# A change to a kernel

A Trainium2 kernel in raw Bass. Each change is traced through the code before it is run; then its result is given, and at the end why.

## The inputs

From the reference program:

~~~python
kernel_name = 'mk_vit_tower_cls_d4_tok_img256_r4_ffa447'
~~~

The reference program's inputs, by name, type and shape:

~~~text
x: float32 [2, 64, 128, 64]
cls_tok: float32 [1, 1, 64]
L0_tok_W: float32 [64, 1152]
L0_attn_x_mix: float32 [6, 64]
L0_attn_W_r: float32 [64, 64]
L0_attn_W_k: float32 [64, 64]
L0_attn_W_v: float32 [64, 64]
L0_attn_W_o: float32 [64, 64]
L0_attn_A_w: float32 [64, 64]
L0_attn_B_w: float32 [64, 64]
L0_attn_b_w: float32 [64]
L0_attn_A_a: float32 [64, 64]
L0_attn_B_a: float32 [64, 64]
L0_attn_b_a: float32 [64]
L0_attn_A_g: float32 [64, 128]
L0_attn_B_g: float32 [128, 64]
L0_attn_k_k: float32 [64]
L0_attn_k_a: float32 [64]
L0_attn_r_k: float32 [64]
L0_attn_gn_w: float32 [64]
L0_attn_gn_b: float32 [64]
L0_ffn_attention_mask: float32 [8, 1, 1, 1024]
L0_ffn_wr: float32 [64, 1]
L0_ffn_br: float32 [1]
L0_ffn_w1: float32 [64, 256]
L0_ffn_b1: float32 [256]
L0_ffn_w2: float32 [256, 64]
L0_ffn_b2: float32 [64]
L1_attn_Wq: float32 [64, 64]
L1_attn_bq: float32 [64]
L1_attn_Wk: float32 [64, 64]
L1_attn_bk: float32 [64]
L1_attn_Wv: float32 [64, 64]
L1_attn_bv: float32 [64]
L1_ffn_ln1_w: float32 [64]
L1_ffn_ln2_w: float32 [64]
L1_ffn_wq: float32 [64, 64]
L1_ffn_wk: float32 [32, 64]
L1_ffn_wv: float32 [32, 64]
L1_ffn_wo: float32 [64, 64]
L1_ffn_router_w: float32 [8, 64]
L1_ffn_w1: float32 [8, 170, 64]
L1_ffn_w2: float32 [8, 64, 170]
L1_ffn_w3: float32 [8, 170, 64]
L2_attn_w_qkv: float32 [192, 64]
L2_attn_w_proj: float32 [64, 64]
L2_attn_qn_w: float32 [2]
L2_attn_kn_w: float32 [2]
L2_ffn_router_w: float32 [32, 64]
L2_ffn_router_b: float32 [32]
L2_ffn_W1: float32 [32, 64, 16]
L2_ffn_b1: float32 [32, 16]
L2_ffn_W2: float32 [32, 16, 64]
L2_ffn_b2: float32 [32, 64]
L3_attn_wq: float32 [512, 65]
L3_attn_wv: float32 [512, 65]
L3_attn_wk: float32 [8, 64]
L3_attn_fanout_w: float32 [64, 65]
L3_attn_a2a: int32 [255]
L3_ffn_gate_w: float32 [64, 8]
L3_ffn_gate_b: float32 [8]
L3_ffn_w1: float32 [8, 64, 256]
L3_ffn_b1: float32 [8, 256]
L3_ffn_w2: float32 [8, 256, 64]
L3_ffn_b2: float32 [8, 64]
~~~

## The kernel

This version passes the check below. Parts that the changes do not touch are left out, as marked.

~~~python
from contextlib import ExitStack
import numpy as np
import concourse.bass as bass
from concourse import mybir
ALU = mybir.AluOpType
ACT = mybir.ActivationFunctionType
F32 = mybir.dt.float32
I32 = mybir.dt.int32
BF16 = mybir.dt.bfloat16
AX = mybir.AxisListType
B = 2
D = 64
SEQ = 1025
P = 114
NT = 9
T = B * NT
PADSEQ = P * NT
COLS = B * PADSEQ
# ... lines 19 to 24 stand in the diff
PATTERN = ("DAPDADADDPDADADA", "DAPDADAPDADADPDA", "DAPDADADDPDADADA", "DAPDADAPDADADPDA")
class Chain:
    def __init__(self, eng, sem):
        self.eng, self.sem, self.n = eng, sem, 0
    def __call__(self, ins):
        self.n += 1
        ins.then_inc(self.sem, 1)
        self.eng.wait_ge(self.sem, self.n)
def constants():
    c = {}
    ident = np.eye(128, dtype=np.float32)
    c["c_ident"] = ident
    c["c_ident2"] = np.concatenate([np.eye(64), np.eye(64)]).astype(np.float32)
    dft = np.zeros((4, 18, 4, 16), np.float64)
    for slot in range(18):
        f, imag = slot % 9, slot // 9
        ang = 2 * np.pi * f * np.arange(16) / 16
        for g in range(4):
            dft[g, slot, g] = (-np.sin(ang) if imag else np.cos(ang)) / 4.0
# ... lines 44 to 61 left out
    rm = np.ones((P, 1), np.float32)
    rm[P - 1] = 0.0
    c["c_rowmask"] = rm
    fold = np.zeros((128, 240), np.float32)
    fold[np.arange(128), 112 + np.arange(128) % 16] = 1.0
    c["c_fold"] = fold
    blk = np.arange(128)
    c["c_block16"] = ((blk[:, None] // 16) == (blk[None, :] // 16)).astype(np.float32)
    inv = 1.0 / 10000.0 ** (np.arange(0, 16, 2, dtype=np.float32) / 16)
    freqs = np.outer(np.arange(PADSEQ, dtype=np.float32), inv)
    cos, sin = np.cos(freqs), np.sin(freqs)
    rope = np.stack([np.concatenate([cos, cos], 1), np.concatenate([-sin, sin], 1)], 1)
    c["c_rope"] = np.ascontiguousarray(rope.reshape(NT, P, 2, 16).transpose(1, 2, 0, 3)).astype(np.float32)
    c["c_negmask"] = np.where(t > s, np.float32(-1e30), np.float32(0))
    e = np.arange(8)
    c["c_before8"] = np.tile((e[None, :] < e[:, None]).astype(np.float32).reshape(1, 8, 8), (P, 1, 1))
    c["c_causal"] = (t >= s).astype(np.float32)
    c["c_keep"] = np.triu(np.ones((128, 128), np.float32))
# ... lines 80 to 85 stand in the diff
    c["c_half"] = np.stack([half == 0, half == 1], 1).astype(np.float32)
    win = np.zeros((128, 2, 47), np.float32)
    for i in range(2):
        win[:64, i, 15] = 1.0 + i
        win[64:, i, 31] = 1.0 + i
    c["c_window"] = win
    maxed = np.array([[PATTERN[i][r % 16] != "A" for r in range(128)] for i in range(4)])
    own = ((np.arange(128)[:, None] // 64) == half[None, :])
    c["c_own"] = -np.stack([own & maxed[i][None, :] for i in range(4)], 1).astype(np.float32)
    c["c_sign"] = np.stack([maxed.T & (half == h)[:, None] for h in range(2)], 2).astype(np.float32)
    ex = np.zeros((96, 8 * 170), np.float32)
    for k in range(24):
# ... lines 98 to 100 left out
def bc(ap, n):
    return ap.unsqueeze(1).to_broadcast([ap.shape[0], n, ap.shape[1]])
def bcl(ap, w):
    return ap.unsqueeze(2).to_broadcast([ap.shape[0], ap.shape[1], w])
class Core:
    def __init__(self, nc, A, ctx):
        self.nc, self.A, self.ctx = nc, A, ctx
        self.ps = ctx.enter_context(nc.psum_tensor("ps", [128, 8, 512], F32))
        self.h = self.sb("h", [P, T, D])
        self.ident = self.sb("ident", [128, 128])
        self.written = nc.alloc_semaphore(name="out_written")
        self.sems = []
    def sb(self, name, shape, dt=F32, ctx=None):
        return (ctx or self.ctx).enter_context(self.nc.sbuf_tensor(name, shape, dt))
    def sem(self, name):
        self.sems.append(self.nc.alloc_semaphore(name=name))
        return self.sems[-1]
# ... lines 118 to 120 left out
            def _(pool):
                self.nc.clear_and_free_semaphores(self.sems)
        self.sems = []
def row(ap, n):
    return ap.unsqueeze(0).to_broadcast([n, ap.shape[0]])
def transposes(nc, K, src, rows, cols, done, free=None):
# ... lines 127 to 133 left out
def pair_transposes(nc, K, x, done):
    for u in range(T // 2):
        ins = nc.tensor.transpose(K.ps[:, u // 3, (u % 3) * P:(u % 3 + 1) * P],
                                  x[:, 2 * u:2 * u + 2, :].rearrange("p a b -> p (a b)"), K.ident[0:P, 0:P])
        if u % 3 == 2:
            ins.then_inc(done, 1)
def layernorm_dve(nc, dve, link, x, out, tmp, st, var_ready, std_ready, eps=1e-5):
# ... lines 141 to 146 left out
    nc.vector.tensor_scalar(st[:, 1, :], st[:, 1, :], 1.0 / w, eps, ALU.mult, ALU.add).then_inc(var_ready, 1)
    dve.wait_ge(std_ready, 1)
    link(nc.vector.reciprocal(st[:, 3, :], st[:, 2, :]))
    link(nc.vector.tensor_tensor(out, out, bcl(st[:, 3, :], w), ALU.mult))
def root_act(nc, act, st, var_ready, std_ready, n=1):
    act.wait_ge(var_ready, n)
    nc.scalar.activation(st[:, 2, :], st[:, 1, :], ACT.Sqrt).then_inc(std_ready, 1)
def stage_embed(nc, K, A):
    with ExitStack() as ctx:
        sb = lambda n, s: K.sb("em_" + n, s, ctx=ctx)
        sem = lambda n: K.sem("em_" + n)
# ... lines 158 to 162 left out
        XT = sb("XT", [128, COLS])
# ... lines 164 to 166 left out
        emb_ps, emb_sb, tr_ps, edge_ok = sem("emb_ps"), sem("emb_sb"), sem("tr_ps"), sem("edge_ok")
        h_ok = sem("h_ok")
        ps = K.ps
        x = A["x"]
        with nc.Block() as block:
            @block.sync
            def _(sp):
                W = A["L0_tok_W"].rearrange("(a g) (s c) -> g s a c", g=4, c=64)
# ... lines 175 to 187 left out
            def _(act):
                for i in range(2):
                    act.wait_ge(wc_ps, i + 1)
                    nc.scalar.copy(Wc[:, :, 32 * i:32 * i + 32].rearrange("p l o -> p o l"),
                                   ps[:, 2 + i, :].rearrange("p (o l) -> p o l", l=16)).then_inc(wc_sb, 1)
                for g in range(NG):
                    act.wait_ge(tr_ps, g + 1)
                    nc.scalar.copy(K.h[:, 3 * g:3 * g + 3, :].rearrange("p a b -> p (a b)"),
                                   ps[0:P, g % 3, 0:192]).then_inc(h_ok, 1)
# ... lines 197 to 213 left out
            def _(pe):
# ... lines 215 to 227 left out
                for b in range(2):
                    pe.wait_ge(x_in[b], 32)
                    pe.wait_ge(pad_ok, b + 1)
                    for l in range(16):
                        for half in range(2):
                            rows = slice(64 * half, 64 * half + 64)
# ... lines 234 to 251 left out
        sb = lambda n, s: K.sb("rw_" + n, s, ctx=outer)
        TM = sb("TM", [P, T, 384])
        pre = dict(rows=sb("rows", [P, 5, 64]), rel=sb("rel", [P, 2, P]), sums=sb("sums", [P, 2]),
                   mask4=sb("mask4", [P, 4, P]), half=sb("half", [P, 8, 64]),
                   scaled_in=K.sem("rw_scaled_in"), chunks_in=K.sem("rw_chunks_in"))
# ... lines 257 to 268 left out
def rwkv_projections(nc, K, A, TM, pre):
    with ExitStack() as ctx:
        sb = lambda n, s: K.sb("rp_" + n, s, ctx=ctx)
        sem = lambda n: K.sem("rp_" + n)
        ps, ident = K.ps, K.ident
        x2 = sb("x2", [P, T, 128])
        tmp = sb("tmp", [P, T, 64])
        st = sb("st", [P, 4, T])
# ... lines 277 to 284 left out
        chain, var_ready, std_ready, x_ready, x_twice = (sem("chain"), sem("var"), sem("std"), sem("x"), sem("x_twice"))
        tr_ps, s_top, s_bot = sem("tr_ps"), sem("s_top"), sem("s_bottom")
# ... lines 287 to 290 left out
        with nc.Block() as block:
            @block.sync
            def _(sp):
                for half in range(2):
                    rows = slice(64 * half, 64 * half + 64)
# ... lines 296 to 310 left out
            def _(pool):
                nc.gpsimd.memset(BB[:], 0.0).then_inc(z_ok, 1)
                pool.wait_ge(z_ok, 1)
                nc.gpsimd.memset(S[64:128, :, 0:1], 0.0).then_inc(z_ok, 1)
                pool.wait_ge(z_ok, 2)
                pool.wait_ge(x_ready, 1)
                nc.gpsimd.tensor_copy(x2[:, :, 64:128], x2[:, :, 0:64]).then_inc(x_twice, 1)
# ... lines 318 to 390 left out
        sb = lambda n, s: K.sb("rs_" + n, s, ctx=ctx)
        sem = lambda n: K.sem("rs_" + n)
        ps, ident = K.ps, K.ident
        rows, rel, sums, c_in = pre["rows"], pre["rel"], pre["sums"], pre["scaled_in"]
        Bt, Kt = BK[:, :, 0], BK[:, :, 1]
        kk = sb("kk", [P, T, 64])
        tmp = sb("tmp", [P, T, 64])
# ... lines 398 to 405 left out
        st = sb("st", [P, 4, T])
        lm = sb("lm", [128, NT, 2])
        chain, achain = sem("chain"), sem("achain")
        w_bias, a_bias, gated, nsq, nroot, cum_ps = (sem("w_bias"), sem("a_bias"), sem("gated"), sem("nsq"),
                                                     sem("nroot"), sem("cum_ps"))
        e_ok, scaled, tr_ps, tr_sb, lm_ps = sem("exps"), sem("scaled"), sem("tr_ps"), sem("tr_sb"), sem("lm_ps")
# ... lines 412 to 447 left out
            def _(pool):
                pool.wait_ge(c_in, 112)
                nc.gpsimd.tensor_tensor(TM[:, :, A_], TM[:, :, A_], bc(rows[:, 1], T), ALU.add).then_inc(a_bias, 1)
                pool.wait_ge(scaled, 1)
                nc.gpsimd.tensor_copy(KK2[:, :, 1], KK).then_inc(kk_twice, 1)
# ... lines 453 to 498 left out
        sb = lambda n, s: K.sb("rc_" + n, s, ctx=ctx)
        ps, ident = K.ps, K.ident
        sem = lambda n: K.sem("rc_" + n)
        M4 = sb("M4", [P, T, 4, P])
        XF = sb("XF", [P, T, P])
        mask4, half, c_in = pre["mask4"], pre["half"], pre["chunks_in"]
# ... lines 505 to 614 left out
                def _(act):
                    for n in range(N):
                        act.wait_ge(t1_ps, n + 1)
                        if n >= GRPS:
                            act.wait_ge(dx_ps, n - GRPS + 1)
                        h = slice(0, P) if n < LAST else HIGH
                        nc.scalar.copy(flat(T1[h, n % GRPS]), ps[h, n % 4, 0:128]).then_inc(t1_sb, 1)
# ... lines 622 to 764 left out
        sb = lambda n, s: K.sb("ro_" + n, s, ctx=ctx)
        sem = lambda n: K.sem("ro_" + n)
        ps = K.ps
        tmp = sb("tmp", [P, T, 64])
        on = sb("on", [P, T, 64])
        st = sb("st", [P, 4, T])
# ... lines 771 to 774 left out
        c_in, chain, var_ready, std_ready = sem("c_in"), sem("chain"), sem("var"), sem("std")
        o_ok, tr_ps, tr_sb, y_ps = sem("o_ok"), sem("tr_ps"), sem("tr_sb"), sem("y_ps")
        with nc.Block() as block:
            @block.sync
            def _(sp):
                sp.dma_start(gn[:, 0, :], row(A["L0_attn_gn_w"], P)).then_inc(c_in, 16)
                sp.dma_start(gn[:, 1, :], row(A["L0_attn_gn_b"], P)).then_inc(c_in, 16)
                sp.wait_ge(z_ok, 1)
                for k in range(2):
                    sp.dma_start(Wo2[64 * k:64 * k + 64, 64 * k:64 * k + 64], A["L0_attn_W_o"]).then_inc(c_in, 16)
            @block.gpsimd
            def _(pool):
                nc.gpsimd.memset(Wo2[:], 0.0).then_inc(z_ok, 1)
# ... lines 788 to 803 left out
            def _(act):
                root_act(nc, act, st[:], var_ready, std_ready)
                for q in range(3):
                    act.wait_ge(tr_ps, q + 1)
                    nc.scalar.copy(OT[:, q], ps[:, q, 0:GRP]).then_inc(tr_sb, 1)
            @block.tensor
            def _(pe):
                pe.wait_ge(o_ok, 1)
                pair_transposes(nc, K, on, tr_ps)
                pe.wait_ge(c_in, 64)
                for q in range(3):
                    pe.wait_ge(tr_sb, q + 1)
                    for k in range(3):
                        ins = nc.tensor.matmul(ps[0:P, 3 + q, 128 * k:128 * k + 128], OT[:, q, k * P:(k + 1) * P],
                                               Wo2[:], start=True, stop=True)
                    ins.then_inc(y_ps, 1)
def stage_depths(nc, K, A):
# ... lines 821 to 823 left out
    PAIRS = T // 2
    with ExitStack() as ctx:
        sb = lambda n, s: K.sb("md_" + n, s, ctx=ctx)
        sem = lambda n: K.sem("md_" + n)
        ps = K.ps
        xn, tmp, st = sb("xn", [P, T, 64]), sb("tmp", [P, T, 64]), sb("st", [P, 4, T])
        wr = sb("wr", [P, 64])
        br = sb("br", [P, 1])
        before = sb("before", [P, P])
        w1, w2 = sb("w1", [128, 256]), sb("w2", [128, 2, 64])
        b1, b2 = sb("b1", [128, 2]), sb("b2", [128, 1])
# ... lines 835 to 840 left out
        XT = sb("XT", [128, PAIRS * P])
        HT = sb("HT", [128, 2, 2, PAIRS * P])
        YT = sb("YT", [128, PAIRS * P])
        c_in, chain, var_ready, std_ready = sem("c_in"), sem("chain"), sem("var"), sem("std")
        x_ok, w_ok, tr_ps, tr_sb, row_ps, row_sb = (sem("x_ok"), sem("w_ok"), sem("tr_ps"), sem("tr_sb"),
                                                    sem("row_ps"), sem("row_sb"))
# ... lines 847 to 989 left out
    H = 8
    with ExitStack() as ctx:
        sb = lambda n, s: K.sb("la_" + n, s, ctx=ctx)
        sem = lambda n: K.sem("la_" + n)
        ps = K.ps
        xn, tmp, st = sb("xn", [P, T, 64]), sb("tmp", [P, T, 64]), sb("st", [P, 4, T])
        Win = sb("Win", [64, 3, 64])
        WT = sb("WT", [65, 192])
        XT = sb("XT", [65, COLS])
        XE = sb("XE", [65, B, 128])
# ... lines 1000 to 1017 left out
        c_in, chain, var_ready, std_ready = sem("c_in"), sem("chain"), sem("var"), sem("std")
        x_ok, wt_ps, wt_sb, tr_ps, tr_sb = sem("x_ok"), sem("wt_ps"), sem("wt_sb"), sem("tr_ps"), sem("tr_sb")
# ... lines 1020 to 1025 left out
        qd_ok, qe_ok, q_ok, stored, loaded = sem("qd_ok"), sem("qe_ok"), sem("q_ok"), sem("stored"), sem("loaded")
# ... lines 1027 to 1241 left out
def rms_dve(nc, dve, link, x, out, tmp, st, wrow, var_ready, std_ready, eps=1e-6):
# ... lines 1243 to 1249 left out
def stage_gqa(nc, K, A):
    with ExitStack() as ctx:
        x2 = K.sb("gq_x", [P, T, 64], ctx=ctx)
        W = ExpertWeights(K, ctx)
        gqa_attention(nc, K, A, x2, W)
        moe_top2(nc, K, A, x2, W)
class ExpertWeights:
    NE, FF = 8, 170
    HID = NE * FF
    NCH = -(-HID // 128)
    def __init__(self, K, ctx):
        self.rows = [min(128, self.HID - 128 * c) for c in range(self.NCH)]
        HID, NCH = self.HID, self.NCH
# ... lines 1263 to 1267 left out
    def inputs(self, K, ctx):
        HID, NCH = self.HID, self.NCH
# ... lines 1270 to 1295 left out
        sb = lambda n, s, dt=F32: K.sb("ga_" + n, s, dt, ctx=ctx)
        sem = lambda n: K.sem("ga_" + n)
        ps = K.ps
        xh, tmp, st, st2 = sb("xh", [P, T, 64]), sb("tmp", [P, T, 64]), sb("st", [P, 4, T]), sb("st2", [P, 4, T])
# ... lines 1300 to 1303 left out
        XT = sb("XT", [128, 3, GRP])
# ... lines 1305 to 1310 left out
        c_in, chain, var_ready, std_ready = sem("c_in"), sem("chain"), sem("var"), sem("std")
        x_ok, wt_ps, wt_sb, tr_ps, tr_sb = sem("x_ok"), sem("wt_ps"), sem("wt_sb"), sem("tr_ps"), sem("tr_sb")
# ... lines 1313 to 1441 left out
        sb = lambda n, s, dt=F32: K.sb("gm_" + n, s, dt, ctx=ctx)
        sem = lambda n: K.sem("gm_" + n)
        ps = K.ps
# ... lines 1445 to 1450 left out
        c_in, z_ok, chain, s_ps, max_ok, aug_ok, t_ps, t_act, t_dve = (
            sem("c_in"), sem("zeros"), sem("chain"), sem("s_ps"), sem("max_ok"), sem("aug_ok"), sem("t_ps"),
            sem("t_act"), sem("t_dve"))
# ... lines 1454 to 1466 left out
            def _(sp):
                sp.dma_start(neg[:], A["c_negmask"]).then_inc(c_in, 16)
# ... lines 1469 to 1591 left out
        sb = lambda n, s, dt=F32: K.sb("gt_" + n, s, dt, ctx=ctx)
        sem = lambda n: K.sem("gt_" + n)
        ps = K.ps
# ... lines 1595 to 1601 left out
        tr_ps, tr_sb, o_ps, chain = sem("tr_ps"), sem("tr_sb"), sem("o_ps"), sem("chain")
        with nc.Block() as block:
            @block.gpsimd
            def _(pool):
                for n, (b, c, j, hp) in enumerate(units):
                    if j >= 3 * c:
                        pool.wait_ge(exp_ok, n + 1)
                        d = PT[:, n % 4, :, 0:P]
                        nc.gpsimd.affine_select(out=d, in_=d, compare_op=ALU.is_ge, fill=0.0, base=0,
                                                pattern=[[0, 2], [1, P]], channel_multiplier=-1).then_inc(mask_ok, 1)
# ... lines 1612 to 1698 left out
    NE, HID, NCH, rows = W.NE, W.HID, W.NCH, W.rows
    KW = 96
    with ExitStack() as ctx:
        sb = lambda n, s, dt=F32: K.sb("mt_" + n, s, dt, ctx=ctx)
        sem = lambda n: K.sem("mt_" + n)
        ps = K.ps
        xf, tmp, st = sb("xf", [P, T, 128]), sb("tmp", [P, T, 64]), sb("st", [P, 4, T])
# ... lines 1706 to 1711 left out
        lg, lt = sb("lg", [P, T, NE]), sb("lt", [P, T, NE])
        lp = sb("lp", [P, T, KW], BF16)
        WT = sb("WT", [KW, COLS], BF16)
        s1 = sb("s1", [P, 4, T])
# ... lines 1716 to 1732 left out
            def _(sp):
                sp.dma_start(lnw[:], row(A["L1_ffn_ln2_w"], P)).then_inc(c_in, 16)
                sp.dma_start(before8[:], A["c_before8"]).then_inc(c_in, 16)
                sp.dma_start(exf[:], A["c_expand"]).then_inc(c_in, 16)
            @block.gpsimd
            def _(pool):
                link = Chain(pool, pch)
                link(nc.gpsimd.memset(lp[:], 0.0))
                pool.wait_ge(c_in, 48)
                link(nc.gpsimd.tensor_copy(ex[:], exf[:]))
# ... lines 1743 to 1818 left out
                def out(g):
                    act.wait_ge(dn_ps, (g + 1) * NCH)
                    if g >= 2:
                        act.wait_ge(bk_ps, g - 1)
                    nc.scalar.copy(OT[:, g % 2], ps[:, 6, 0:GRP]).then_inc(dn_sb, 1)
# ... lines 1824 to 1851 left out
                def down(n):
                    g, c = n // NCH, n % NCH
                    r = rows[c]
                    pe.wait_ge(hid_ok, n + 1)
                    if c == 0 and g:
                        pe.wait_ge(dn_sb, g)
                    half = 64 * (n % 2)
                    nc.tensor.matmul(ps[half:half + 64, 6, 0:GRP], w2T[0:r, c], H[0:r, n % 4], start=(c < 2),
                                     stop=(c >= NCH - 2)).then_inc(dn_ps, 1)
# ... lines 1861 to 1928 left out
            def _(sp):
                sp.dma_start(W3[:], A["L2_attn_w_qkv"].rearrange("(a o) d -> o a d", a=3)).then_inc(c_in, 16)
                sp.dma_start(wp[:], A["L2_attn_w_proj"]).then_inc(c_in, 16)
                sp.dma_start(qkw[:, 0], row(A["L2_attn_qn_w"], 128)).then_inc(c_in, 16)
                sp.dma_start(qkw[:, 1], row(A["L2_attn_kn_w"], 128)).then_inc(c_in, 16)
            @block.gpsimd
            def _(pool):
                nc.gpsimd.memset(zero[:], 0.0).then_inc(zero_ok, 1)
                nc.gpsimd.memset(V1[:], 1.0).then_inc(ones_ok, 1)
# ... lines 1938 to 2099 left out
            def _(sp):
                sp.dma_start(keep[:], A["c_keep"]).then_inc(c_in, 16)
# ... lines 2102 to 2254 left out
def pairs_project(nc, K, A, Yt, YL, wpT):
    with ExitStack() as ctx:
# ... lines 2257 to 2262 left out
        with nc.Block() as block:
# ... lines 2264 to 2283 left out
            def _(act):
                for g in range(4):
                    act.wait_ge(yt_ps, g + 1)
                    nc.scalar.copy(YT[:, g // 2, 512 * (g % 2):512 * (g % 2) + 512], ps[0:64, g, :]).then_inc(yt_sb, 1)
            @block.vector
            def _(dve):
                nc.vector.memset(YT[:, :, SEQ:PADSEQ], 0.0).then_inc(last_sb, 1)
                dve.wait_ge(last_ps, 1)
                nc.vector.tensor_copy(YT[:, :, SEQ - 1], ps[0:64, 4, 0:2]).then_inc(last_sb, 1)
                for g in range(NG):
                    dve.wait_ge(o_ps, g + 1)
                    hh = K.h[:, 3 * g:3 * g + 3, :].rearrange("p a b -> p (a b)")
                    nc.vector.tensor_tensor(hh, ps[0:P, (5 + g) % 8, 0:192], hh, ALU.add)
def routed(nc, K, A, pre, E, FF, names, capacity):
    BIG = 1e30
    HID = E * FF
    NCH = HID // 128
    rw, rb, w1n, b1n, w2n, b2n = names
    XR = 96
    RING = 8
    with ExitStack() as ctx:
# ... lines 2305 to 2307 left out
        xo, tmp, st = sb("xo", [P, T, XR]), sb("tmp", [P, T, 64]), sb("st", [P, 4, T])
        rwT = sb("rwT", [64, E])
        rin = sb("rin", [E, 64]) if not capacity else None
        rbias = sb("rbias", [P, E])
        first = sb("first", [P, E])
        W1 = sb("W1", [XR, HID])
        W2 = sb("W2", [128, NCH, 64])
        b2 = sb("b2", [XR, 64])
        eye = sb("eye", [XR, E])
        XT = sb("XT", [XR, COLS])
        lg, key = sb("lg", [P, T, E]), sb("key", [P, T, E])
        s1 = sb("s1", [P, 4, T])
# ... lines 2320 to 2322 left out
        c_in, wz_ok, chain, var_ready, std_ready = sem("c_in"), sem("wz_ok"), sem("chain"), sem("var"), sem("std")
        x_ok, tr_ps, tr_sb, w1_ok, rw_ps, rw_sb = (sem("x_ok"), sem("tr_ps"), sem("tr_sb"), sem("w1_ok"),
                                                   sem("rw_ps"), sem("rw_sb"))
        lg_ps, one_ok, xo_ps, xo_sb, z_ok = sem("lg_ps"), sem("one_ok"), sem("xo_ps"), sem("xo_sb"), sem("zeros")
        up_ps, re_act, re_dve, dn_ps, dn_sb, bk_ps, bk_ok = (sem("up_ps"), sem("re_act"), sem("re_dve"), sem("dn_ps"),
                                                             sem("dn_sb"), sem("bk_ps"), sem("bk_ok"))
        if capacity:
            tri, onesP = sb("tri", [P, P]), sb("onesP", [P, P])
            rmask, pos = sb("rmask", [P, 1]), sb("pos", [P, T, E])
            run = sb("run", [P, T, E])
            yy, mk, cst = sb("yy", [P, 2, 192]), sb("mk", [P, 2, 192], mybir.dt.uint32), sb("cst", [P, 3, 192])
            e_ok, le_ok, oh_ok, cum_ps = sem("e_ok"), sem("le_ok"), sem("oh_ok"), sem("cum_ps")
        N = NG * NCH
        n_in = 9 if not capacity else 11
        with nc.Block() as block:
# ... lines 2338 to 2357 left out
            def _(pool):
                nc.gpsimd.memset(xo[:, :, 64:XR], 0.0).then_inc(z_ok, 1)
                pool.wait_ge(z_ok, 1)
                nc.gpsimd.memset(W1[64:XR], 0.0).then_inc(z_ok, 1)
                pool.wait_ge(z_ok, 2)
                nc.gpsimd.memset(b2[64:XR], 0.0).then_inc(z_ok, 1)
            @block.vector
            def _(dve):
# ... lines 2366 to 2411 left out
                def back(g):
                    dve.wait_ge(bk_ps, g + 1)
                    s = slice(3 * g, 3 * g + 3)
                    hh = K.h[:, s].rearrange("p a b -> p (a b)")
# ... lines 2416 to 2423 left out
                    FMAX = 3.4028234663852886e38
# ... lines 2425 to 2444 left out
            def _(act):
# ... lines 2446 to 2449 left out
                if not capacity:
                    act.wait_ge(rw_ps, 1)
                    nc.scalar.copy(rwT[:], ps[0:64, 6, 0:E]).then_inc(rw_sb, 1)
                else:
                    act.wait_ge(e_ok, 1)
                    nc.scalar.activation(lg[:], lg[:], ACT.Exp).then_inc(le_ok, 1)
                for g in range(NG):
                    act.wait_ge(xo_ps, g + 1)
                    nc.scalar.copy(XT[:, g * GRP:(g + 1) * GRP], ps[0:XR, g, 0:GRP]).then_inc(xo_sb, 1)
                def out(g):
                    act.wait_ge(dn_ps, (g + 1) * NCH)
                    act.wait_ge(bk_ok, g) if g else None
                    nc.scalar.copy(OT[:, g % 2], ps[:, 4 + g % 2, 0:GRP]).then_inc(dn_sb, 1)
                for g in range(NG):
                    for c in range(0, NCH, 2):
                        n = g * NCH + c
                        act.wait_ge(up_ps, n + 1)
                        if n >= RING:
                            act.wait_ge(dn_ps, n - RING + 1)
                        nc.scalar.activation(H[:, n % RING], ps[:, n % 4, 0:GRP], ACT.Relu).then_inc(re_act, 1)
# ... lines 2470 to 2473 left out
            def _(pe):
                pe.wait_ge(x_ok, 1)
                transposes(nc, K, lambda t: xo[:, t, 0:64], P, 64, tr_ps)
                pe.wait_ge(c_in, 16 * n_in)
                if not capacity:
                    nc.tensor.transpose(ps[0:64, 6, 0:E], rin[:], K.ident[0:E, 0:E]).then_inc(rw_ps, 1)
                    pe.wait_ge(rw_sb, 1)
                pe.wait_ge(tr_sb, NG)
# ... lines 2482 to 2485 left out
                ins.then_inc(lg_ps, 1)
# ... lines 2487 to 2489 left out
                if capacity:
                    pe.wait_ge(oh_ok, 2)
                    k2 = key[:].rearrange("p t e -> p (t e)")
                    nc.tensor.matmul(ps[0:P, 6, 0:T * E], tri[:], k2, start=True, stop=True)
                    nc.tensor.matmul(ps[0:P, 7, 0:T * E], onesP[:], k2, start=True, stop=True).then_inc(cum_ps, 1)
                pe.wait_ge(w1_ok, 1)
                pe.wait_ge(xo_sb, NG)
                def down(n):
                    g, c = n // NCH, n % NCH
                    pe.wait_ge(re_dve if n % 2 else re_act, n // 2 + 1)
                    if c == 0 and g >= 2:
                        pe.wait_ge(dn_sb, g - 1)
                    o = ps[64 * (c % 2):64 * (c % 2) + 64, 4 + g % 2, 0:GRP]
                    if c == 0:
                        nc.tensor.matmul(o, b2[64:XR], XT[64:XR, g * GRP:(g + 1) * GRP], start=True, stop=False)
                    nc.tensor.matmul(o, W2[:, c], H[:, n % RING], start=(c == 1), stop=(c >= NCH - 2)).then_inc(dn_ps, 1)
                def turn(g):
                    pe.wait_ge(dn_sb, g + 1)
# ... lines 2508 to 2513 left out
                for n in range(N + 2):
                    if n < N:
                        g, c = n // NCH, n % NCH
                        if n >= 4:
                            pe.wait_ge(re_dve if n % 2 else re_act, (n - 4) // 2 + 1)
                        nc.tensor.matmul(ps[:, n % 4, 0:GRP], W1[:, c * 128:(c + 1) * 128],
                                         XT[:, g * GRP:(g + 1) * GRP], start=True, stop=True).then_inc(up_ps, 1)
                    if n % 2 and n >= 3:
                        down(n - 3)
                        down(n - 2)
                        if (n - 2) % NCH == NCH - 1 and (n - 2) // NCH:
                            turn((n - 2) // NCH - 1)
                turn(NG - 1)
# ... lines 2527 to 2534 stand in the diff
    with ExitStack() as ctx:
        sb = lambda n, s, dt=F32: K.sb("ds_" + n, s, dt, ctx=ctx)
        xn = sb("xn", [P, T, 128])
        SelT = sb("SelT", [128, 2, PADSEQ])
        fT = sb("fT", [65, 64])
        acc = sb("acc", [128, B, 2, 64])
        with ExitStack() as inner:
            si = lambda n, s, dt=F32: K.sb("di_" + n, s, dt, ctx=inner)
            QH = si("QH", [128, 8, SELP])
            KH, NK = si("KH", [128, 8, SELP]), si("NK", [128, 8, SELP])
            VR = si("VR", [128, B, 4, 8, 65])
            KS = si("KS", [128, B, 4, 4])
# ... lines 2547 to 2549 left out
def distance_prepare(nc, K, A, xn, SelT, fT, QH, KH, NK, VR, KS):
    with ExitStack() as ctx:
# ... lines 2552 to 2569 left out
        c_in, z_ok, chain, var_ready, std_ready = sem("c_in"), sem("zeros"), sem("chain"), sem("var"), sem("std")
        x_ok, sel_ok, w_ps, w_sb, g_ps, g_sb, xd_ok = (sem("x_ok"), sem("sel_ok"), sem("w_ps"), sem("w_sb"),
                                                       sem("g_ps"), sem("g_sb"), sem("xd_ok"))
        q_ps, q_sb, v_ps, v_sb, ks_ps = sem("q_ps"), sem("q_sb"), sem("v_ps"), sem("v_sb"), sem("ks_ps")
        with nc.Block() as block:
            @block.sync
            def _(sp):
                sp.dma_start(ai[:], row(A["L3_attn_a2a"], P)).then_inc(c_in, 16)
                sp.dma_start(ci[:, 0:1], A["L3_attn_a2a"][0:128].unsqueeze(1)).then_inc(c_in, 16)
                sp.dma_start(ci[0:127, 1:2], A["L3_attn_a2a"][128:NSEL].unsqueeze(1)).then_inc(c_in, 16)
                sp.dma_start(tok[:], A["c_token"]).then_inc(c_in, 16)
                sp.dma_start(tokrow[:], row(A["c_tokenrow"], 128)).then_inc(c_in, 16)
# ... lines 2582 to 2592 left out
            def _(pool):
                nc.gpsimd.memset(XG1[64:65], 1.0).then_inc(z_ok, 1)
                pool.wait_ge(z_ok, 1)
                nc.gpsimd.memset(XG1[64:65, :, NSEL:SELP], 0.0).then_inc(z_ok, 1)
            @block.vector
            def _(dve):
# ... lines 2599 to 2601 left out
                nc.vector.tensor_copy(xn[:, :, 64:128], xn[:, :, 0:64]).then_inc(x_ok, 1)
# ... lines 2603 to 2608 left out
                for i in range(NT):
                    nc.vector.tensor_scalar(Sel[:, i], af[:], tok[:, i:i + 1], None, ALU.is_equal).then_inc(sel_ok, 1)
# ... lines 2611 to 2686 left out
def distance_attend(nc, K, A, QH, KH, NK, VR, KS, acc):
# ... lines 2688 to 2695 left out
    with ExitStack() as ctx:
# ... lines 2697 to 2704 left out
        c_in, qa_ok, red_ps, exp_ok, av_ps, av_sb, chain = (
# ... lines 2706 to 2708 left out
        with nc.Block() as block:
            @block.sync
            def _(sp):
                sp.dma_start(win[:], A["c_window"]).then_inc(c_in, 16)
                sp.dma_start(own[:], A["c_own"]).then_inc(c_in, 16)
# ... lines 2714 to 2746 left out
            def _(act):
                def exps(e):
# ... lines 2749 to 2751 left out
                    nc.scalar.activation(PP[:, e % 8], ps[:, e % 4, 0:SELP], ACT.Exp, scale=-0.125,
                                         bias=KS[:, e // 16, e % 4, e // 4 % 4:e // 4 % 4 + 1]).then_inc(exp_ok, 1)
                for n, (u, k, m) in enumerate(groups):
# ... lines 2755 to 2757 left out
                    if by[n] == "A":
                        if n >= RING:
                            act.wait_ge(red_ps, n - RING + 1)
                        for q in range(keys(k, m)):
                            s = 64 * k + 16 * q + m
                            ins = nc.scalar.activation(AD[:, n % RING, q], QA[:, u % 2], ACT.Abs,
                                                       bias=NK[:, u, s:s + 1])
# ... lines 2765 to 2828 left out
            def _(pool):
                nc.gpsimd.memset(YT[64:65], 1.0).then_inc(one_ok, 1)
# ... lines 2831 to 2850 left out
            def _(act):
                for g in range(NG):
                    act.wait_ge(s_ps, g + 1)
                    nc.scalar.activation(flat(sig, g), ps[0:P, g, 0:192], ACT.Sigmoid, scale=1.702).then_inc(sig_ok, 1)
                for g in range(NG):
                    act.wait_ge(tr_ps, g + 1)
                    nc.scalar.copy(YT[0:64, g * GRP:(g + 1) * GRP], ps[0:64, g, 0:GRP]).then_inc(tr_sb, 1)
            @block.vector
            def _(dve):
                nc.vector.tensor_tensor(K.h[:], K.h[:], xn[:, :, 0:64], ALU.add).then_inc(x_ok, 1)
                for g in range(NG):
                    dve.wait_ge(sig_ok, g + 1)
                    nc.vector.tensor_tensor(flat(y, g), ps[0:P, g, 0:192], flat(sig, g), ALU.mult).then_inc(y_ok, 1)
                dve.wait_ge(x_ok, 1)
                for g in range(NG):
                    dve.wait_ge(o_ps, g + 1)
                    nc.vector.tensor_tensor(flat(K.h, g), ps[0:P, g, 0:192], flat(K.h, g), ALU.add)
# ... lines 2868 to 2879 left out
            def _(sp):
                for b in range(B):
                    sp.dma_start(out[b, 0:8 * P, :].rearrange("(t p) d -> p t d", p=P),
                                 K.h[:, b * NT:b * NT + 8, :]).then_inc(written, 16)
                    sp.dma_start(out[b, 8 * P:SEQ, :], K.h[0:P - 1, b * NT + 8, :]).then_inc(written, 16)
                sp.wait_ge(written, 64)
# ... lines 2886 to 2900 left out
~~~

## The check

Each version is built for the chip and then run in the instruction-level simulator with its race detector on. The run must end, and the outputs must be finite and agree with the reference within bounds. A version can fail by a data race, a semaphore race, a deadlock, NaN or inf, wrong values, a read of memory that it has not written, or a refusal by the build. The simulator fills memory that was never written with NaN and refuses most reads of bytes that still belong to an earlier tile.

## Change 1, to the kernel above

~~~diff
--- before.py
+++ after.py
@@ -19,6 +19,7 @@
 GRP = 3 * P
 NG = T // 3
 LAST = P - 2
+SLOTS = 336
 DECAY = -0.6065306597126334
 MID = 56
 LEVELS = (2, 4, 8, 16, 32)
@@ -80,6 +81,9 @@
     for n in (8, 32):
         c[f"c_eye{n}"] = np.eye(n, dtype=np.float32)
         c[f"c_first{n}"] = np.tile(np.arange(n, 0, -1, dtype=np.float32)[None, :], (P, 1))
+    slot = np.arange(8, dtype=np.float32) * SLOTS - 1
+    c["c_slot"] = np.tile(slot[None, :], (P, 1)).astype(np.float32)
+    c["c_dump"] = (8 * SLOTS + np.arange(T, dtype=np.float32)[None, :] * P + np.arange(P)[:, None]).astype(np.float32)
     c["c_token"] = np.ascontiguousarray(np.arange(PADSEQ, dtype=np.float32).reshape(NT, P).T)
     c["c_tokenrow"] = np.arange(PADSEQ, dtype=np.float32)
     half = (np.arange(128) // 16) % 2
@@ -2527,8 +2531,251 @@
 def stage_switch(nc, K, A):
     routed(nc, K, A, "sw_", 32, 16, ["L2_ffn_" + n for n in ("router_w", "router_b", "W1", "b1", "W2", "b2")], None)
 def stage_capacity(nc, K, A):
-    slots = -(-5 * B * SEQ // (4 * 8))
-    routed(nc, K, A, "cp_", 8, 256, ["L3_ffn_" + n for n in ("gate_w", "gate_b", "w1", "b1", "w2", "b2")], slots)
+    E, FF, HALF, PARTS_ = 8, 256, 4, 3
+    CAP = -(-5 * B * SEQ // (4 * 8))
+    TILE = SLOTS // PARTS_
+    ROWS = E * SLOTS + T * P
+    with ExitStack() as ctx:
+        sb = lambda n, s, dt=F32: K.sb("cp_" + n, s, dt, ctx=ctx)
+        sem = lambda n: K.sem("cp_" + n)
+        ps = K.ps
+        xbuf = nc.dram_tensor("cp_xbuf", [ROWS, 64], F32, kind="Internal").ap()
+        ybuf = nc.dram_tensor("cp_ybuf", [ROWS, 64], F32, kind="Internal").ap()
+        xo, tmp, st = sb("xo", [P, T, 64]), sb("tmp", [P, T, 64]), sb("st", [P, 4, T])
+        gate, rbias, first = sb("gate", [128, E]), sb("rbias", [P, E]), sb("first", [P, E])
+        tri, onesP, rmask = sb("tri", [P, P]), sb("onesP", [P, P]), sb("rmask", [P, 1])
+        slot, dump = sb("slot", [P, E]), sb("dump", [P, T])
+        W1, W2 = sb("W1", [128, HALF, FF]), sb("W2", [128, 2 * E, 64])
+        b1in, b2in = sb("b1in", [2 * E, 128]), sb("b2in", [HALF, 128])
+        bT = sb("bT", [128, 2 * E + HALF])
+        zero = sb("zero", [128, 24 * 64])
+        XT = sb("XT", [128, T // 2 * P])
+        lg, key, pos, run = sb("lg", [P, T, E]), sb("key", [P, T, E]), sb("pos", [P, T, E]), sb("run", [P, T, E])
+        s1 = sb("s1", [P, 8, T])
+        idx = sb("idx", [P, T], mybir.dt.uint32)
+        XS = sb("XS", [TILE, HALF, PARTS_, 2, 64])
+        XE = sb("XE", [128, HALF, SLOTS])
+        H = sb("H", [128, 2 * HALF, 2, SLOTS])
+        OE = sb("OE", [128, HALF, SLOTS])
+        YS = sb("YS", [TILE, HALF, PARTS_, 2, 64])
+        YG = sb("YG", [P, T, 64])
+        mk, cst = sb("mk", [P, 2, 192], mybir.dt.uint32), sb("cst", [P, 3, 192])
+        c_in, zero_ok, zeroed, chain, var_ready, std_ready = (sem("c_in"), sem("zero"), sem("zeroed"), sem("chain"),
+                                                              sem("var"), sem("std"))
+        x_ok, b_ps, b_sb, tr_ps, tr_sb, lg_ps, e_ok, le_ok, oh_ok, cum_ps = (
+            sem("x_ok"), sem("b_ps"), sem("b_sb"), sem("tr_ps"), sem("tr_sb"), sem("lg_ps"), sem("e_ok"), sem("le_ok"),
+            sem("oh_ok"), sem("cum_ps"))
+        idx_ok, sent, back_in, slots_in, xe_ps, xe_sb = (sem("idx_ok"), sem("sent"), sem("back_in"), sem("slots_in"),
+                                                         sem("xe_ps"), sem("xe_sb"))
+        up_ps, re_act, re_dve, dn_ps, dn_sb, ys_ps, ys_sb, stored = (
+            sem("up_ps"), sem("re_act"), sem("re_dve"), sem("dn_ps"), sem("dn_sb"), sem("ys_ps"), sem("ys_sb"),
+            sem("stored"))
+        rows = lambda buf, h, e: buf[(HALF * h + e) * SLOTS:(HALF * h + e + 1) * SLOTS].rearrange("(i p) d -> p i d",
+                                                                                               p=TILE)
+        with nc.Block() as block:
+            @block.sync
+            def _(sp):
+                for h in range(2):
+                    sp.dma_start(gate[64 * h:64 * h + 64], A["L3_ffn_gate_w"]).then_inc(c_in, 16)
+                sp.dma_start(rbias[:], row(A["L3_ffn_gate_b"], P)).then_inc(c_in, 16)
+                sp.dma_start(first[:], A["c_first8"]).then_inc(c_in, 16)
+                sp.dma_start(tri[:], A["c_causal"]).then_inc(c_in, 16)
+                sp.dma_start(rmask[:], A["c_rowmask"]).then_inc(c_in, 16)
+                sp.dma_start(slot[:], A["c_slot"]).then_inc(c_in, 16)
+                sp.dma_start(dump[:], A["c_dump"]).then_inc(c_in, 16)
+                sp.dma_start(b1in[:], A["L3_ffn_b1"].rearrange("e (j p) -> (e j) p", j=2)).then_inc(c_in, 16)
+                for h in range(2):
+                    sp.dma_start(b2in[:, 64 * h:64 * h + 64], A["L3_ffn_b2"][HALF * h:HALF * h + HALF]
+                                 ).then_inc(c_in, 16)
+                sp.wait_ge(zero_ok, 1)
+                sp.dma_start(xbuf[0:E * SLOTS].rearrange("(p k) d -> p (k d)", p=128),
+                             zero[:, 0:E * SLOTS // 128 * 64]).then_inc(zeroed, 16)
+                sp.dma_start(ybuf[E * SLOTS:ROWS].rearrange("(p k) d -> p (k d)", p=P),
+                             zero[0:P, 0:T * 64]).then_inc(zeroed, 16)
+                for h in range(2):
+                    sp.dma_start(W1[64 * h:64 * h + 64],
+                                 A["L3_ffn_w1"][HALF * h:HALF * h + HALF].rearrange("e d f -> d e f")).then_inc(c_in, 16)
+                sp.dma_start(W2[:], A["L3_ffn_w2"].rearrange("e f d -> (e f) d").rearrange("(c p) d -> p c d", p=128)
+                             ).then_inc(c_in, 16)
+                sp.wait_ge(sent, 16 * T)
+                for e in range(HALF):
+                    for h in range(2):
+                        sp.dma_start(XS[:, e, :, h, :], rows(xbuf, h, e)).then_inc(slots_in, 16)
+                for e in range(HALF):
+                    sp.wait_ge(ys_sb, e + 1)
+                    for h in range(2):
+                        sp.dma_start(rows(ybuf, h, e), YS[:, e, :, h, :]).then_inc(stored, 16)
+            @block.gpsimd
+            def _(pool):
+                nc.gpsimd.memset(zero[:], 0.0).then_inc(zero_ok, 1)
+                pool.wait_ge(zeroed, 32)
+                pool.wait_ge(idx_ok, 1)
+                for t in range(T):
+                    nc.gpsimd.indirect_dma_start(xbuf[:, :], bass.IndirectOffsetOnAxis(ap=idx[:, t:t + 1], axis=0),
+                                                 xo[:, t, :], None, bounds_check=ROWS - 1, oob_is_err=False
+                                                 ).then_inc(sent, 16)
+                pool.wait_ge(stored, 16 * 2 * HALF)
+                for t in range(T):
+                    nc.gpsimd.indirect_dma_start(YG[:, t, :], None, ybuf[:, :],
+                                                 bass.IndirectOffsetOnAxis(ap=idx[:, t:t + 1], axis=0),
+                                                 bounds_check=ROWS - 1, oob_is_err=False).then_inc(back_in, 16)
+            @block.vector
+            def _(dve):
+                link = Chain(dve, chain)
+                tt = nc.vector.tensor_tensor
+                link(nc.vector.memset(onesP[:], 1.0))
+                for k, v in enumerate((1e4, -1e4, 0.0)):
+                    link(nc.vector.memset(cst[:, k], v))
+                layernorm_dve(nc, dve, link, K.h[:], xo[:], tmp[:], st[:], var_ready, std_ready)
+                nc.vector.tensor_copy(st[:, 0, :], st[:, 3, :]).then_inc(x_ok, 1)
+                dve.wait_ge(c_in, 16 * 14)
+                logits = ps[0:P, 6:8, 0:T // 2 * E].rearrange("p i (u e) -> p i u e", e=E)
+                dve.wait_ge(lg_ps, 1)
+                link(tt(lg[:].rearrange("p (u i) e -> p i u e", i=2), logits,
+                        rbias[:].unsqueeze(1).unsqueeze(1).to_broadcast([P, 2, T // 2, E]), ALU.add))
+                link(nc.vector.tensor_reduce(s1[:, 0], lg[:], AX.X, ALU.max))
+                tt(lg[:], lg[:], bcl(s1[:, 0], E), ALU.subtract).then_inc(e_ok, 1)
+                dve.wait_ge(le_ok, 1)
+                link(nc.vector.tensor_reduce(s1[:, 1], lg[:], AX.X, ALU.add))
+                link(nc.vector.reciprocal(s1[:, 1], s1[:, 1]))
+                link(tt(lg[:], lg[:], bcl(s1[:, 1], E), ALU.mult))
+                link(nc.vector.tensor_reduce(s1[:, 0], lg[:], AX.X, ALU.max))
+                link(tt(key[:], lg[:], bcl(s1[:, 0], E), ALU.is_equal))
+                link(tt(key[:], key[:], bc(first[:], T), ALU.mult))
+                link(nc.vector.tensor_reduce(s1[:, 1], key[:], AX.X, ALU.max))
+                link(tt(key[:], key[:], bcl(s1[:, 1], E), ALU.is_equal))
+                for b in range(B):
+                    t = b * NT + NT - 1
+                    nc.vector.tensor_scalar(key[:, t], key[:, t], rmask[:, 0:1], None, ALU.mult).then_inc(oh_ok, 1)
+                dve.wait_ge(oh_ok, 2)
+                link(tt(pos[:], key[:], bc(slot[:], T), ALU.mult))
+                link(nc.vector.tensor_reduce(s1[:, 4], pos[:], AX.X, ALU.add))
+                link(tt(s1[:, 4], s1[:, 4], dump[:], ALU.subtract))
+                dve.wait_ge(cum_ps, 1)
+                link(nc.vector.memset(run[:, 0], 0.0))
+                for t in range(1, T):
+                    link(tt(run[:, t], ps[0:P, 7, E * (t - 1):E * t], run[:, t - 1], ALU.add))
+                link(tt(pos[:], ps[0:P, 6, 0:T * E].rearrange("p (t e) -> p t e", e=E), run[:], ALU.add))
+                link(tt(pos[:], pos[:], key[:], ALU.mult))
+                link(nc.vector.tensor_reduce(s1[:, 2], pos[:], AX.X, ALU.add))
+                link(nc.vector.tensor_scalar(s1[:, 3], s1[:, 2], 0.5, None, ALU.is_gt))
+                link(nc.vector.scalar_tensor_tensor(s1[:, 3], s1[:, 2], float(CAP), s1[:, 3], ALU.is_le, ALU.mult))
+                link(tt(s1[:, 4], s1[:, 4], s1[:, 2], ALU.add))
+                link(tt(s1[:, 4], s1[:, 4], s1[:, 3], ALU.mult))
+                link(tt(s1[:, 4], s1[:, 4], dump[:], ALU.add))
+                nc.vector.tensor_copy(idx[:], s1[:, 4]).then_inc(idx_ok, 1)
+                link(tt(s1[:, 3], s1[:, 3], s1[:, 0], ALU.mult))
+                for e in range(1, HALF, 2):
+                    dve.wait_ge(xe_ps, e + 1)
+                    nc.vector.tensor_copy(XE[:, e], ps[:, e, 0:SLOTS]).then_inc(xe_sb, 1)
+                for u in range(2 * HALF):
+                    e, j = HALF + u // 2, u % 2
+                    dve.wait_ge(up_ps, u + 1)
+                    nc.vector.tensor_scalar(H[:, u, 1], ps[:, 5 + 2 * (u % 2), 0:SLOTS], bT[:, 2 * e + j:2 * e + j + 1],
+                                            0.0, ALU.add, ALU.max).then_inc(re_dve, 1)
+                for e in range(HALF):
+                    dve.wait_ge(ys_ps, e + 1)
+                    nc.vector.tensor_copy(YS[:, e].rearrange("p i h d -> p (i h d)"), ps[0:TILE, 4 + e, 0:384]
+                                          ).then_inc(ys_sb, 1)
+                FMAX = 3.4028234663852886e38
+                for g in range(NG):
+                    s = slice(3 * g, 3 * g + 3)
+                    if g == NG - 1:
+                        dve.wait_ge(back_in, 16 * T)
+                    else:
+                        dve.wait_ge(back_in, 16 * (3 * g + 3))
+                    hh = K.h[:, s].rearrange("p a b -> p (a b)")
+                    y = YG[:, s].rearrange("p a b -> p (a b)")
+                    link(tt(YG[:, s], YG[:, s], bcl(s1[:, 3, s], 64), ALU.mult))
+                    for k, (op, v) in enumerate(((ALU.is_gt, FMAX), (ALU.is_lt, -FMAX), (ALU.not_equal, None))):
+                        if v is None:
+                            link(tt(mk[:, g % 2], y, y, op))
+                        else:
+                            link(nc.vector.tensor_scalar(mk[:, g % 2], y, v, None, op))
+                        link(nc.vector.copy_predicated(y, mk[:, g % 2], cst[:, k]))
+                    link(tt(hh, y, hh, ALU.add))
+            @block.scalar
+            def _(act):
+                def out(e):
+                    act.wait_ge(dn_ps, e + 1)
+                    nc.scalar.activation(OE[:, e], ps[:, e, 0:SLOTS], ACT.Identity,
+                                         bias=bT[:, 2 * E + e:2 * E + e + 1]).then_inc(dn_sb, 1)
+                root_act(nc, act, st[:], var_ready, std_ready)
+                act.wait_ge(b_ps, 1)
+                nc.scalar.copy(bT[:], ps[:, 3, 0:2 * E + HALF]).then_inc(b_sb, 1)
+                for g in range(3):
+                    act.wait_ge(tr_ps, g + 1)
+                    nc.scalar.copy(XT[:, g * GRP:(g + 1) * GRP], ps[:, g, 0:GRP]).then_inc(tr_sb, 1)
+                act.wait_ge(e_ok, 1)
+                nc.scalar.activation(lg[:], lg[:], ACT.Exp).then_inc(le_ok, 1)
+                for e in range(0, HALF, 2):
+                    act.wait_ge(xe_ps, e + 1)
+                    nc.scalar.copy(XE[:, e], ps[:, e, 0:SLOTS]).then_inc(xe_sb, 1)
+                for u in range(2 * HALF):
+                    e, j = u // 2, u % 2
+                    act.wait_ge(up_ps, u + 1)
+                    nc.scalar.activation(H[:, u, 0], ps[:, 4 + 2 * (u % 2), 0:SLOTS], ACT.Relu,
+                                         bias=bT[:, 2 * e + j:2 * e + j + 1]).then_inc(re_act, 1)
+                    if j and e:
+                        out(e - 1)
+                out(HALF - 1)
+            @block.tensor
+            def _(pe):
+                pe.wait_ge(c_in, 16 * 14)
+                nc.tensor.transpose(ps[:, 3, 0:2 * E], b1in[:], K.ident[0:2 * E, 0:2 * E])
+                nc.tensor.transpose(ps[:, 3, 2 * E:2 * E + HALF], b2in[:], K.ident[0:HALF, 0:HALF]).then_inc(b_ps, 1)
+                pe.wait_ge(x_ok, 1)
+                pair_transposes(nc, K, xo, tr_ps)
+                for t in range(T):
+                    r = slice(64 * (t % 2), 64 * (t % 2) + 64)
+                    pe.wait_ge(tr_sb, t // 6 + 1)
+                    ins = nc.tensor.matmul(ps[0:P, 6 + t % 2, t // 2 * E:(t // 2 + 1) * E],
+                                           XT[r, t // 2 * P:(t // 2 + 1) * P], gate[r], start=True, stop=True)
+                ins.then_inc(lg_ps, 1)
+                pe.wait_ge(oh_ok, 2)
+                k2 = key[:].rearrange("p t e -> p (t e)")
+                nc.tensor.matmul(ps[0:P, 6, 0:T * E], tri[:], k2, start=True, stop=True)
+                nc.tensor.matmul(ps[0:P, 7, 0:T * E], onesP[:], k2, start=True, stop=True).then_inc(cum_ps, 1)
+                pe.wait_ge(idx_ok, 1)
+                pe.wait_ge(b_sb, 1)
+                for e in range(HALF):
+                    pe.wait_ge(slots_in, 16 * 2 * HALF)
+                    for i in range(PARTS_):
+                        ins = nc.tensor.transpose(ps[:, e, i * TILE:(i + 1) * TILE],
+                                                  XS[:, e, i].rearrange("p h d -> p (h d)"), K.ident[0:TILE, 0:TILE])
+                    ins.then_inc(xe_ps, 1)
+                def up(u):
+                    e, j = u // 2, u % 2
+                    if j == 0:
+                        pe.wait_ge(xe_sb, HALF)
+                    if u >= 2:
+                        pe.wait_ge(re_act, u - 1)
+                        pe.wait_ge(re_dve, u - 1)
+                    for h in range(2):
+                        r = slice(64 * h, 64 * h + 64)
+                        ins = nc.tensor.matmul(ps[:, 4 + 2 * (u % 2) + h, 0:SLOTS], W1[r, e, j * 128:j * 128 + 128],
+                                               XE[r, e], start=True, stop=True)
+                    ins.then_inc(up_ps, 1)
+                def down(e):
+                    pe.wait_ge(re_act, 2 * e + 2)
+                    pe.wait_ge(re_dve, 2 * e + 2)
+                    for j in range(2):
+                        for h in range(2):
+                            ins = nc.tensor.matmul(ps[64 * h:64 * h + 64, e, 0:SLOTS],
+                                                   W2[:, 2 * (HALF * h + e) + j], H[:, 2 * e + j, h], start=j == 0,
+                                                   stop=j == 1, skip_group_check=True)
+                    ins.then_inc(dn_ps, 1)
+                for u in range(2 * HALF):
+                    up(u)
+                    if u % 2 and u > 1:
+                        down(u // 2 - 1)
+                down(HALF - 1)
+                for e in range(HALF):
+                    pe.wait_ge(dn_sb, e + 1)
+                    for i in range(PARTS_):
+                        ins = nc.tensor.transpose(ps[0:TILE, 4 + e, 128 * i:128 * i + 128],
+                                                  OE[:, e, i * TILE:(i + 1) * TILE], K.ident[:])
+                    ins.then_inc(ys_ps, 1)
 NSEL = 255
 SELP = 256
 def stage_distance(nc, K, A):
~~~

### Trace

1. The diff in order.
   - `SLOTS = 336` is added.
   - `c_slot` is [114, 8] and `c_dump` is [114, 18].
   - `stage_capacity` no longer calls `routed`. It scatters tokens by indirect DMA into DRAM `cp_xbuf`, runs eight experts on 336 slots each, stores to `cp_ybuf` and gathers into `YG`. It uses PSUM banks 0-7 and new semaphores, among them `c_in`, `zeroed`, `sent`, `slots_in`, `stored` and `back_in` for DMAs.

2. Constants and rows. ROWS = 8·336 + 18·114 = 2688 + 2052 = 4740. `c_dump` runs from 2688 to 2688 + 17·114 + 113 = 4739. CAP = ceil(10250/32) = 321, below 336. A kept token gets (336e − 1) − dump + rank + dump = 336e + rank − 1, with rank 1..321, so it stays inside its expert. A dropped or masked one gets the dump row, because the product with `s1[:, 3]` is 0. All values are exact in fp32, and indices are in bounds and distinct.

3. Is any DRAM row read unwritten? The zero of `xbuf[0:2688]` takes 2688/128·64 = 1344 columns of `zero`, which has 1536. The zero of `ybuf[2688:4740]` takes 18·64 = 1152. Pool waits `zeroed` at 32, the total of both DMAs, before any scatter. The other `ybuf` rows come from eight stores. Every row read has a writer.

4. Does `c_in` reach 16·14? Gate 2, rbias, first, tri, rmask, slot, dump make 8. `b1in` makes 9, `b2in` 11, `W1` 13, `W2` 14. The last three follow `zero_ok`, which Pool raises without any wait. PE and DVE wait only for the total, so this holds.

5. Router, PE side.
   - Bias transposes fill bank 3 columns 0:20, and ACT copies them after `b_ps`.
   - `pair_transposes` fills banks 0-2.
   - Logits: t = 0 uses rows 0:64 and bank 6, t = 1 rows 64:128 and bank 7, t = 17 bank 7 columns 64:72, with `tr_sb` waits of 1, 2, 3 by t//6 + 1. Different row tiles write different banks, as the Trainium skill's PSUM page asks.
   - `tri` and `onesP` rewrite banks 6 and 7 after `oh_ok` 2, which follows DVE's logits read.

6. Router, DVE and ACT side. `lg` is subtracted with `e_ok`, exponentiated by ACT after it, and read after `le_ok`. Each later step is inside `link`, which waits on `chain`. The two `oh_ok` writes touch t = 8 and 17, and `dve.wait_ge(oh_ok, 2)` closes them. `s1[:, 0]` keeps the top probability for the later weight.

7. Are banks 0-3 safe when `XS` transposes land? PE has waited `tr_sb` 3 and `b_sb` 1. `XS[:, e, i]` is [112, 128], the output [128, 112], three per bank, 336 columns. ACT copies e = 0, 2 and DVE e = 1, 3. Both raise `xe_sb`, but the only wait is for all 4, so mixing the increments is harmless. The input wait is `slots_in` 128, the total of eight loads, for every e.

8. Expert loop.
   - up(0) writes banks 4, 5; up(1) 6, 7; up(2) returns to 4, 5 after `re_act` and `re_dve` 1. up(7) waits for 6, so buffer 5 is consumed.
   - h = 0 and h = 1 go to different banks.
   - down(e) writes bank e, both partition halves, after both counts reach 2e + 2. `start=j == 0` clears only the quadrants of its own half.
   - Old contents of banks 0-3 were taken by `xe_sb` 4.

9. Can ACT and PE deadlock? ACT at u = 3 raises `re_act` 4 and then waits `dn_ps` 1. PE issues down(0) after up(3), needing only counts of 2. At the end down(3) needs 8 and 8, then `out(3)` waits `dn_ps` 4. No cycle.

10. Is `bT` visible to DVE and ACT? PE passes `b_sb` before its transposes, and their `up_ps` is what both consumers await. Columns 2e + j with e up to 7 and 16 + e agree with the transposes.

11. Output. PE transposes `OE` after `dn_sb` e + 1 into banks 4-7, three blocks of 128 columns, 384 read. The last H reads finished before down(3). `ys_sb` is raised by engine instructions in order, so `sp.wait_ge(ys_sb, e + 1)` is sound. Pool waits `stored` at 128, the total of eight stores.

12. Gather. Pool issues 18 indirect DMAs back to back, each `.then_inc(back_in, 16)`, with no wait between them. DVE waits for
    `dve.wait_ge(back_in, 16 * (3 * g + 3))` when g < 5: 48 at g = 0, 144 at g = 2, 240 at g = 4. At g = 5 it waits 288, the total. Does a count of 48 prove that gathers 0, 1 and 2 have landed?

13. The Trainium skill's page "DMA: Bandwidth & Descriptors" says no. A DMA's increment comes as +1 from each of up to 16 engines that finish independently, and when several DMAs in flight share one semaphore, a later one's increments can fill the count. Sharing one queue is no substitute. At g = 0, 48 can be met by pieces from gathers 3 to 17 while part of `YG[:, 2]` is outstanding. DVE then reads and rewrites `YG[:, 0:3]` in `tt(YG[:, s], YG[:, s], ...)`.

14. Does another wait order it? Between `ys_sb` and this loop DVE waits on nothing else from the gathers, and the DMAs wait only on `stored` beforehand. Every other shared DMA count in this hunk (`c_in`, `zeroed`, `sent`, `slots_in`, `stored`) is awaited at its total. Here five waits are met by different sets of increments. The 288 at g = 5 comes after those reads, so it cannot cover them.

15. Operands and space. The indirect DMAs are on Pool, no Pool or DMA operand is in PSUM, and each DVE instruction has one PSUM input. The largest new tensor, `H`, is 8·2·336·4 = 21504 bytes per partition, and all tensors of the stage come to roughly 90 KiB.

16. Weighing. Slot arithmetic, banks, expert ordering and deadlock checks close. What stays open is `back_in`: intermediate waits on one semaphore shared by 18 DMAs in flight, which exists on every schedule as an ambiguous wait and only on some as stale bytes. The forecast is a semaphore race at the g = 0 wait, with the remaining doubt whether the detector treats one Pool queue's DMAs as completing in order.

Verdict before the run: it fails with a semaphore race (chance of passing: 24 in 100).

### Result

The version failed with a semaphore race.

~~~text
SemaphoreRace: DVE (I-17142) waits for semaphore $177 cp_back_in >= 48, which can be met by Pool (I-16945) (incremented it to 16), Pool (I-16948) (incremented it to 32), Pool (I-16951) (incremented it to 48) and also by Pool (I-16987) (incremented it to 240), Pool (I-16990) (incremented it to 256), Pool (I-16993) (incremented it to 272): on hardware the wait may pass after either.
~~~

## Trying a fix

Steps 12 to 14 found this fault. The wait for 48 on `cp_back_in` is DVE's at g = 0; increments to 16, 32 and 48 are gathers 0 to 2, and those to 240, 256 and 272 are gathers 14 to 16. Only the total of 288 is unambiguous.

~~~diff
--- before.py
+++ after.py
@@ -2681,8 +2681,5 @@
                 for g in range(NG):
                     s = slice(3 * g, 3 * g + 3)
-                    if g == NG - 1:
-                        dve.wait_ge(back_in, 16 * T)
-                    else:
-                        dve.wait_ge(back_in, 16 * (3 * g + 3))
+                    dve.wait_ge(back_in, 16 * T)
                     hh = K.h[:, s].rearrange("p a b -> p (a b)")
                     y = YG[:, s].rearrange("p a b -> p (a b)")
~~~

Pool issues 18 gathers of 16 each, so 288 needs every increment and no other can stand in; `YG` is then complete before g = 0 touches it. Pool waits only on `stored` before the gathers, never on this DVE loop, so no cycle arises. No semaphore or space is added. The other shared DMA counts are awaited at their totals. The remaining risk is a second fault hidden by this one, such as wrong values or a left-out line. Chance of passing: 88 in 100.

The patched version passed the check.

The run confirms that the total of 288 clears the race; it was not run on a chip. The patch cures the fault with more order than needed: groups 0 to 4 now wait for later gathers too, so scaling can no longer overlap those still landing. "Pool waits only on `stored` before the gathers" is false: `zeroed` and `idx_ok` are awaited earlier. DVE raises `idx_ok` before this loop, so there is still no cycle.

## Why change 1 failed

The deciding rule is on the DMA page of the Trainium skill, as step 13 applies it. An uncounted increment would be safe if it were ordered after the wait or after the counted increments; those of the later gathers are ordered after neither. Before the change the call to `routed` had no gather: its `back` waits on `bk_ps`.

A chip is exposed too: the same page reports stale partitions seen on trn2 when in-flight DMAs shared a semaphore. For this kernel it is not run, and a DVE read-modify-write of `YG[:, s]` could also be overwritten by the late gather.

The trace in hindsight. The forecast of the trace was right, and steps 12 to 14 decided it. Step 6 is false in "Each later step is inside `link`": `nc.vector.tensor_copy(idx[:], s1[:, 4]).then_inc(idx_ok, 1)` is not linked; its consumers wait for `idx_ok`. Step 11 is false in "The last H reads finished before down(3)": `down(3)` itself reads `H`; what finished are the reads of banks 4-7, by its waits on `re_act` and `re_dve` at 8. Step 10 gives `up_ps` to the transposes, which raise `xe_ps`; `up_ps` comes from the later matmuls of `up`, so `bT` is still visible. Step 14 is false in "the DMAs wait only on `stored` beforehand", because Pool has also passed `zeroed` and `idx_ok`; neither orders the gathers among themselves. Step 15 should say at most one PSUM input, since many of the DVE instructions have none. The failing result settles the doubt of step 16 for this wait: the detector does not treat the increments of these gathers, all on one Pool queue and one semaphore, as landing in order.

To carry over. When several DMAs issued without a wait between them share one semaphore, compare every wait with the total of all increments that can have begun before it passes; a wait below that total does not say which DMAs have landed.
